# A change to a kernel

A Trainium2 kernel in raw Bass. Each change is traced through the code before it is run; then its result is given, and at the end why.

## The inputs

From the reference program:

~~~python
kernel_name = 'mk_vit_tower_postln_d2_tok_img768_r4_590d81'
~~~

The reference program's inputs, by name, type and shape:

~~~text
x: float32 [32, 96, 96, 3]
L0_tok_W_proj: float32 [768, 192]
L0_tok_b_proj: float32 [192]
L0_tok_cls_token: float32 [1, 1, 192]
L0_tok_pos_embedding: float32 [37, 192]
L0_attn_U_Q: float32 [96, 192]
L0_attn_V_Q: float32 [192, 96]
L0_attn_U_K: float32 [96, 192]
L0_attn_V_K: float32 [192, 96]
L0_attn_U_V: float32 [96, 192]
L0_attn_V_V: float32 [192, 96]
L0_attn_bias_q: float32 [192]
L0_attn_bias_k: float32 [192]
L0_attn_bias_v: float32 [192]
L0_attn_M_U: float32 [16, 64]
L0_attn_M_V: float32 [64, 16]
L0_ffn_slots: float32 [64, 192]
L0_ffn_scale: float32 [64]
L0_ffn_fc1_weight: float32 [64, 192, 768]
L0_ffn_fc1_bias: float32 [64, 768]
L0_ffn_fc2_weight: float32 [64, 768, 192]
L0_ffn_fc2_bias: float32 [64, 192]
L0_ffn_norm_weight: float32 [192]
L1_attn_Wq: float32 [192, 384]
L1_attn_Wk: float32 [192, 384]
L1_attn_Wv: float32 [192, 192]
L1_attn_lambda_p: float32 [12, 1, 1]
L1_attn_Wo: float32 [192, 192]
L1_attn_bo: float32 [192]
L1_ffn_P: float32 [8, 192, 16]
L1_ffn_C: float32 [8, 64, 16]
L1_ffn_W1: float32 [8, 64, 16, 32]
L1_ffn_b1: float32 [8, 64, 32]
L1_ffn_W2: float32 [8, 64, 32, 16]
L1_ffn_b2: float32 [8, 64, 16]
L1_ffn_G1: float32 [128, 64]
L1_ffn_g1b: float32 [64]
L1_ffn_G2: float32 [64, 192]
L1_ffn_g2b: float32 [192]
~~~

## The kernel

This version passes the check below. Parts that the changes do not touch are left out, as marked.

~~~python
from contextlib import ExitStack
import concourse.bass as bass
from concourse import mybir
B, T, D = 32, 37, 192
NPATCH = T - 1
PD = 768
PC = PD // 128
NH, HD = 12, 16
HH = NH // 2
FH = D // 2
R0 = 96
RM = 64
SLOTS = 64
HID = 768
HC = HID // 128
PAIRS = B // 2
QP = 4
QB = 2 * QP
QUADS = PAIRS // QP
QT = QB * T
ROWS = 64 + T
GS = 4
GROUPS = SLOTS // GS
TOK = B * T
SEG, SR, SM, SH, SK, SG = 8, 16, 64, 32, 4, 64
CH = SM * SH // 128
TC = 396
TP = 3 * TC
TT = 10
TZ = TT * 128
PARTS = 3
ZR = 6 * SR + PARTS
# ... lines 33 to 36 left out
def tower(nc, io):
# ... lines 38 to 42 left out
    ds = bass.ds
# ... lines 44 to 48 left out
    def nth(step, per, n):
        return step * per + n
# ... lines 51 to 53 left out
    with ExitStack() as ctx:
        def sb(name, shape, dt=f32):
            return ctx.enter_context(nc.sbuf_tensor(name, shape, dt))
        def sem(name):
# ... lines 58 to 66 stand in the diff
                n *= x
            words = n // (2 if dt == bf16 else 1)
            ap = home[0:rows, at:at + words]
            if dt != f32:
                ap = ap.bitcast(dt)
            names = "abcde"[:len(shape)]
            kw = {c: x for c, x in zip(names, shape)}
            return ap.rearrange(f"p ({' '.join(names)}) -> p {' '.join(names)}", **kw)
        class Tenants:
            def __init__(self, home, at=0):
                self.home, self.at = home, at
            def __call__(self, shape, dt=f32):
                ap = tenant(self.home, shape[0], self.at, shape[1:], dt)
# ... lines 80 to 82 left out
                self.at += n // (2 if dt == bf16 else 1)
                assert self.at <= self.home.shape[1], (self.at, self.home.shape)
                return ap
# ... lines 86 to 96 stand in the diff
        w_v1 = late([FH, 2, D])
        w_o1 = late([FH, 2, D])
        gate_parts = tenant(stream, 128, 0, [PARTS, 4, TZ], bf16)
        zs = tenant(stream, ZR, PARTS * 4 * TZ // 2, [SEG, TP], bf16)
        ws = tenant(early, PARTS * 32, 0, [2 * SEG, TP], bf16)
        ident = sb("ident", [128, 128])
        hmask = sb("hmask", [FH, HH])
        bmask = sb("bmask", [FH, FH])
        rowc = sb("rowc", [128, 6, D])
        embed_add = sb("embed_add", [128, D])
        lam = sb("lam", [128, NH])
        negh = sb("negh", [128, QP])
        prep = Tenants(early, PC * QB * T + PC * D + KH)
# ... lines 110 to 117 left out
        bias_qk = sb("bias_qk", [FH, 2, 2])
        mixer = prep([FH, FH])
        u_qm = prep([R0, D])
        middle = sb("middle", [128, PARTS * 4 * 64 + SM // 8 * 64])
# ... lines 122 to 126 left out
        b2s = w([128, PARTS, 4, 128], bf16)
        gate_sel = w([PARTS * 32, SM // 8, 128], bf16)
        bias_qm = sb("bias_qm", [FH, 2])
        bias_km = sb("bias_km", [FH, 2, HH])
        slots = prep([SLOTS, D])
        slot_scale = sb("slot_scale", [SLOTS, 1])
        slot_n = sb("slot_n", [SLOTS, 4])
        slot_dir = prep([SLOTS, D])
        slots_t = sb("slots_t", [FH, 2, SLOTS])
        slot_sel = sb("slot_sel", [GS, 128])
        out1_b = sb("out1_b", [SG, 1])
        h1_all = sb("h1_all", [128, PAIRS, D])
        h3_all = h1_all
        combine_all = sb("combine_all", [128, PAIRS, ROWS])
        work = sb("work", [128, WORK])
        w = Tenants(work)
        v_blk = w([128, QB, HH, 2 * (HD + 1)])
        probs = w([128, 2, HH, 2, 64])
# ... lines 145 to 158 left out
        h_t = w([FH, 2, QB, T])
        q_t = w([FH, 2, 2, QB * T])
        sq = tenant(work, 128, w.at, [QP, D])
        shifted = w([128, 2, NH, T])
        turned = w.at
        probs_t = w([128, 2, HH, ROWS])
        tok_t = w([FH, QP, 2, ROWS])
        xn = w([128, QP, D])
        tok = attn
        r = Tenants(work, turned)
        cw2 = r([128, QP, SLOTS])
        dw = r([128, QP, T])
        dw2 = r([128, QP, T])
        disp = r([128, QP, SLOTS])
        ce = r([128, QP, SLOTS])
        de = r([128, QP, T])
# ... lines 175 to 181 stand in the diff
        moe_end = w.at
        w = Tenants(work)
        w2 = w([128, CH, SEG, 32])
        act_out = w([128, 4, TC])
        gated = tenant(work, 128, w.at, [8, TC])
        w.at += 4 * TC
        z = w([128, TZ])
        z_left = w([128, TP])
        z_parts = w([128, PARTS, TP], bf16)
        mlp_out = w([128, 2, TC])
        w = Tenants(work, CH * SEG * 32)
        scored = w([128, 2, 2, SEG, SM + SK])
        z_tile = w([128, 2, 128])
        top8 = w([128, 2, SEG, 8])
        top4 = w([128, 2, SEG, 8])
        top_e = w([128, 2, SEG, SK])
        gate_sum = w([128, 2, 2, SEG])
        assert w.at <= CH * SEG * 32 + 8 * TC
        w = Tenants(early)
        y2 = w([128, PAIRS, D])
        x3_t = w([FH, 2, B, T])
        comb_r = w([128, QP, ROWS])
        w = Tenants(work, CH * SEG * 32 + 8 * TC + TZ)
        gate_e = w([128, 2, SEG * SM])
        gate = w([128, 2, SEG * SM])
        gate_left = w([128, 2, SEG * SM])
        P = ctx.enter_context(nc.psum_tensor("P", [128, 8, 512], f32))
# ... lines 209 to 221 left out
        s_consts = sem("s_consts_set")
# ... lines 223 to 248 left out
        s_y = sem("s_slot_inputs")
        s_yt = sem("s_slot_inputs_taken")
        s_keep = sem("s_h1_kept")
        SMALL_LOADS = [
# ... lines 253 to 255 left out
            (slot_sel, "slot_sel"), (out1_b, "out1_b")]
        SMALL = 16 * len(SMALL_LOADS)
        def pe_turn(pe, L, it, src, ready, per, past=0):
# ... lines 259 to 266 left out
        def take_turned(eng, copy, L, it, g, dst):
            eng.wait_ge(L["h_turned"], nth(it, 2, g + 1))
            src = P[0:FH, 4 + g, :].rearrange("p (j k e r) -> p j k e r", j=2, k=2, e=2)
            for j in range(2):
                copy(dst[:, :, 4 * g + 2 * j:4 * g + 2 * j + 2, :], src[:, j, :, :, 0:T]).then_inc(L["h_t"], 1)
# ... lines 272 to 282 left out
        def pe_v(pe, L, it, maps, w_v):
            if maps == 2:
                pe.wait_ge(L["k_ready_a"], nth(it, HH * maps, HH))
                pe.wait_ge(L["k_ready_v"], nth(it, HH * maps, HH))
            for b in range(QB):
                for e in range(2):
                    for kc in range(2):
                        mm = pe.matmul(P[64 * e:64 * e + T, v_bank(maps) + b // 4, (b % 4) * FH:(b % 4 + 1) * FH],
                                       h_t[:, kc, b, :], w_v[:, kc, e * FH:(e + 1) * FH],
                                       start=(kc == 0), stop=(kc == 1), skip_group_check=True)
                if b % 4 == 3:
                    mm.then_inc(L["v_made"], 1)
        def pe_scores(pe, L, it, maps, u, k_heads):
            j, m = u // maps, u % maps
            if u == 0:
                pe.wait_ge(L["q_ready"], nth(it, 2 * maps, 2 * maps))
                pe.wait_ge(L["k_ready_a"], nth(it, HH * maps, HH * maps))
                pe.wait_ge(L["k_ready_v"], nth(it, HH * maps, HH * maps))
            if u >= 2:
                pe.wait_ge(L["shifted"], nth(it, QP * maps, u - 1))
            for e in range(2):
                b = 2 * j + e
                for mc in range(2):
                    mm = pe.matmul(P[64 * e:64 * e + T, u % 2, mc * HH * T:(mc + 1) * HH * T],
                                   q_t[:, m, mc, b * T:(b + 1) * T], k_heads[:, m, mc, b, :, :],
                                   start=True, stop=True, skip_group_check=True)
            mm.then_inc(L["scores"], 1)
        def pe_turn_probs(pe, L, it, maps, u):
# ... lines 311 to 313 left out
            for hp in range(HH):
# ... lines 315 to 317 left out
        def pe_mix(pe, L, it, maps, u):
# ... lines 319 to 324 left out
            for e in range(2):
                for hp in range(HH):
                    w2 = 2 * (HD + 1)
                    mm = pe.matmul(P[64 * e:64 * e + T, 2 + u % 2, hp * w2:(hp + 1) * w2],
                                   probs_t[0:ROWS, u % 2, hp, 64 * e:64 * e + T], v_blk[0:ROWS, 2 * j + e, hp, :],
                                   start=True, stop=True, skip_group_check=True)
            mm.then_inc(L["mixed"], 1)
        def pe_attention(pe, L, it, maps, k_heads, after_first=None, before_turn=None, beside_mix=None):
# ... lines 333 to 346 left out
        def act_q(act, L, it, maps, which, bias, k_heads):
            for m in which:
# ... lines 349 to 353 left out
                for h in range(HH):
# ... lines 355 to 357 left out
        def dve_k(dve, L, it, maps, which, bias, k_heads):
            for m in which:
                dve.wait_ge(L["k_made"], nth(it, 2 * maps, 2 * m + 2))
                for h in range(HH):
                    src = P[0:FH, 4 * m + 3, 0:QT].rearrange("p (b t) -> p b t", t=T)
                    if bias is None:
                        ins = dve.tensor_scalar(k_heads[:, m, 1, :, h, :], src, hmask[:, h:h + 1], None, ALU.mult)
                    else:
                        ins = dve.tensor_scalar(k_heads[:, m, 1, :, h, :], src, hmask[:, h:h + 1],
                                                bias_km[:, 1, h:h + 1], ALU.mult, ALU.add)
                    ins.then_inc(L["k_ready_v"], 1)
        def dve_v(dve, L, it, maps, bias):
            for half in range(2):
                dve.wait_ge(L["v_made"], nth(it, 2, half + 1))
                for e in range(2):
                    rows = slice(64 * e, 64 * e + T)
                    src = P[rows, v_bank(maps) + half, 0:4 * FH].rearrange("p (b h d) -> p b h d", b=4, d=HD)
                    dst = v_blk[rows, 4 * half:4 * half + 4, :, e * (HD + 1):e * (HD + 1) + HD]
                    if bias:
                        add = spread(rowc[rows, 3, 0:FH].rearrange("p (h d) -> p h d", d=HD), 1, 4)
                        ins = dve.tensor_tensor(dst, src, add, ALU.add)
                    else:
                        ins = dve.tensor_copy(dst, src)
                    ins.then_inc(L["v_ready"], 1)
# ... lines 382 to 400 left out
        def act_attention(act, L, it, maps, after_first=None):
# ... lines 402 to 431 left out
        def dve_attention(dve, L, it, maps, between=None):
# ... lines 433 to 449 left out
        def take_rows(act, it, turned, taken, bank):
            for g in range(2):
                act.wait_ge(turned, nth(it, 2, g + 1))
                act.copy(tok_t[:, 2 * g:2 * g + 2, :, :].rearrange("p j k t -> p (j k t)"),
                         P[0:FH, bank + g, 0:4 * ROWS]).then_inc(taken, 1)
        def dve_ln(dve, L, it, src, dst):
            ln_moments(dve, L, it, src)
            ln_scale(dve, L, it, src, dst)
# ... lines 458 to 464 left out
        def ln_scale(dve, L, it, src, dst):
            dve.wait_ge(L["rstd"], nth(it, 1, 1))
            for j in range(QP):
                dve.tensor_scalar(dst[0:ROWS, j, :], src[0:ROWS, j, :], mv[0:ROWS, j, 0:1], rstd[0:ROWS, j:j + 1],
                                  ALU.subtract, ALU.mult).then_inc(L["h_out"], 1)
        def pool_rstd(pool, L, it):
            settle(pool, L["mv"], nth(it, QP, QP))
            pool.tensor_scalar(var_e[0:ROWS, :], mv[0:ROWS, :, 1], EPS, None, ALU.add).then_inc(L["var"], 1)
            pool.wait_ge(L["var"], nth(it, 1, 1))
            pool.tensor_tensor(rstd[0:ROWS, :], var_e[0:ROWS, :], negh[0:ROWS, :], ALU.pow).then_inc(L["rstd"], 1)
        fc2_b = sb("fc2_b", [GS, 2, D])
        w = Tenants(stream, PARTS * 4 * TZ // 2 + ZW)
        z_proj = w([FH, 2, 128])
        out1_w = w([128, 2, SG])
        out2_w = w([SG, D])
        w = Tenants(early, SEG * TP)
        score_w = w([128, SEG * SM])
# ... lines 482 to 484 left out
        split_out = w([128, PARTS, 512], bf16)
        out_t = tenant(combine_all[:, :, :].rearrange("p a b -> p (a b)"), SG, 0, [TP])
        y_dram = dram("y_dram", [SLOTS, B, D], f32)
        w1_dram = dram("w1_dram", [PARTS, 128, SM * SH], bf16)
        b1_dram = dram("b1_dram", [PARTS, 128, 128], bf16)
        z_dram = dram("z_dram", [PARTS, 128, TP], bf16)
        s_late2 = sem("s_mlp_weights_loaded")
        s_fc1 = [sem("s_fc1_even"), sem("s_fc1_odd")]
        s_fc2 = [sem("s_fc2_even"), sem("s_fc2_odd")]
        s_yr = sem("s_slot_inputs_staged")
# ... lines 495 to 546 left out
        s_ug = sem("s_unit_gated")
        s_u2 = sem("s_unit_summed")
        s_ac = sem("s_segments_taken")
        s_o1 = sem("s_out1_made")
# ... lines 551 to 559 stand in the diff
                sp.dma_start(fc2[:, g], io["fc2"][g]).then_inc(s_fc2[g], 16)
                sp.dma_start(fc2_b[:, g, :], io["fc2_b"][g]).then_inc(s_fc2[g], 16)
        def moe_sync(sp):
            def store(g, u):
                sp.dma_start(y_dram.rearrange("s b d -> (s b) d")[ds(g * 128, 128), :], y_out[:, u, :]).then_inc(s_yd[u], 16)
            with sp.Fori(1, GROUPS // 2) as it:
                for u in range(2):
# ... lines 567 to 569 left out
                    sp.dma_start(fc2[:, u], io["fc2"][it * 2 + u]).then_inc(s_fc2[u], 16)
                    sp.dma_start(fc2_b[:, u, :], io["fc2_b"][it * 2 + u]).then_inc(s_fc2[u], 16)
# ... lines 572 to 576 left out
            for dst, name in ((w_q1, "w_q1"), (w_k1, "w_k1"), (w_v1, "w_v1"), (w_o1, "w_o1")):
                sp.dma_start(dst, io[name]).then_inc(s_late, 16)
            for u in range(2):
                sp.wait_ge(s_yd[u], 16 + 16 * (GROUPS // 2))
            for e in range(2):
                sp.dma_start(y2[64 * e:64 * e + SLOTS, :, :],
                             y_dram.rearrange("s (p e) d -> e s p d", e=2)[e]).then_inc(s_y2, 16)
            for dst, name in ((z_proj, "z_proj"), (out1_w, "out1_w"), (out2_w, "out2_w"),
                              (score_w, "score_w")):
                sp.dma_start(dst, io[name]).then_inc(s_late2, 16)
            sp.wait_ge(s_split_out, 16 * 5)
            w1v = w1_dram.rearrange("n (s r) c -> n r s c", r=SR)
            for k, part in enumerate((0, 0, 0, 1, 1, 2)):
                sp.dma_start(w1s[SR * k:SR * (k + 1), :, :], w1v[part]).then_inc(s_w1s, 16)
            b1v = b1_dram.rearrange("n (o s a) c -> n o s (a c)", o=1, s=SEG)
            for part in range(PARTS):
                sp.dma_start(w1s[6 * SR + part:6 * SR + part + 1, :, :], b1v[part]).then_inc(s_w1s, 16)
# ... lines 594 to 607 stand in the diff
                        mm = pe.transpose(P[:, 4 + c // 3, (c % 3) * 128:(c % 3 + 1) * 128],
                                          hidden[:, u, c // 3, (c % 3) * 128:(c % 3 + 1) * 128], ident[:, :])
                    mm.then_inc(s_hp, 1)
                    pe.wait_ge(s_ht, nth(it, 2, u + 1))
                    pe.wait_ge(s_fc2[u], nth(it, 32, 32))
                    pe.matmul(P[:, 6 + u, 0:D], slot_sel[:, :], fc2_b[:, u, :],
                              start=True, stop=False, skip_group_check=True)
                    for c in range(HC):
                        for j in range(GS):
                            mm = pe.matmul(P[32 * j:32 * j + B, 6 + u, 0:D], hidden_t[:, u, c, B * j:B * (j + 1)],
                                           fc2[:, u, c, j, :], start=False, stop=(c == HC - 1), skip_group_check=True)
                    mm.then_inc(s_fo, 1)
        def moe_act(act):
# ... lines 621 to 628 stand in the diff
            with dve.Fori(0, GROUPS // 2) as it:
                for u in range(2):
                    dve.wait_ge(s_hp, nth(it, 2, u + 1))
# ... lines 632 to 636 left out
        def split_pool(pool):
            def parts(rows, cols, out, base):
                src, left = split_in[0:rows, 0:cols], split_left[0:rows, 0:cols]
# ... lines 640 to 648 left out
            for n in range(4):
                pool.dma_start(split_in[:, :], io["w1"][:, n * 512:(n + 1) * 512]).then_inc(s_split_in, 16)
# ... lines 651 to 655 left out
            pool.dma_start(split_in[:, 0:128], io["b1"]).then_inc(s_split_in, 16)
# ... lines 657 to 660 left out
            pool.dma_start(split_in[:, :], io["b2"]).then_inc(s_split_in, 16)
            pool.wait_ge(s_split_in, 16 * 6)
            parts(128, 512, b2s[:, :, :, :].rearrange("p n s r -> p n (s r)"), 20)
            for n in range(2):
                pool.dma_start(split_in[0:PARTS * 32, :], io["gate_sel"][:, n]).then_inc(s_split_in, 16)
                pool.wait_ge(s_split_in, 16 * (7 + n))
                pool.tensor_copy(gate_sel[:, 4 * n:4 * n + 4, :].rearrange("p c m -> p (c m)"),
                                 split_in[0:PARTS * 32, :]).then_inc(s_split, 1)
# ... lines 669 to 675 left out
        def l1_pe(pe):
            def combine(quad, j):
                pe.wait_ge(s_cr, nth(quad, 1, 1))
                pe.matmul(P[0:ROWS, 2 + j % 2, MIX:MIX + D], comb_r[:, j, :],
                          y2[:, ds(quad * QP + j, 1), :].rearrange("p a d -> p (a d)"),
                          start=True, stop=True, skip_group_check=True).then_inc(s_mix, 1)
# ... lines 682 to 690 left out
            def step(it, first, last):
# ... lines 692 to 704 left out
                for j in range(QP):
                    pe.wait_ge(s_att, nth(it, 2, j // 2 + 1))
                    for kc in range(2):
                        mm = pe.matmul(P[0:ROWS, 4 + j // 2, (j % 2) * D:(j % 2 + 1) * D], tok_t[:, j, kc, :], w_o1[:, kc, :],
                                       start=(kc == 0), stop=(kc == 1), skip_group_check=True)
# ... lines 710 to 721 left out
        def l1_dve(dve):
            def combined(quad, j):
                dve.wait_ge(s_mix, nth(quad, QP, j + 1))
                dve.tensor_tensor(xn[0:ROWS, j:j + 1, :], P[0:ROWS, 2 + j % 2, MIX:MIX + D].unsqueeze(1),
                                  h1_all[0:ROWS, ds(quad * QP + j, 1), :], ALU.add).then_inc(L0["resid"], 1)
# ... lines 727 to 729 left out
            def step(it, first, last):
# ... lines 731 to 741 left out
                if not last:
                    def scale():
                        dve.wait_ge(s_hb, nth(it, 1, 1))
                        ln_scale(dve, L0, it + (QUADS + 1), xn, h_in)
                    between.update({k + 2: lambda k=k: combined(it + 1, k) for k in range(QP)})
                    between[6] = lambda: ln_moments(dve, L0, it + (QUADS + 1), xn)
# ... lines 748 to 760 left out
            ln_moments(dve, L0, QUADS, xn)
            ln_scale(dve, L0, QUADS, xn, h_in)
# ... lines 763 to 766 left out
        def take_x3(eng, copy, quad, g):
            eng.wait_ge(LO["h_turned"], nth(quad, 2, g + 1))
            src = P[0:FH, 4 + g, :].rearrange("p (j k e r) -> p j k e r", j=2, k=2, e=2)
            for j in range(2):
                copy(x3_t[:, :, ds(quad * QB + (4 * g + 2 * j), 2), :], src[:, j, :, :, 0:T]).then_inc(LO["h_t"], 1)
        def l1_act(act):
            def step(it, first, last):
                act_q(act, L1, it, 2, (1,), None, k_heads1)
                act_attention(act, L1, it, 2, None if first else lambda: take_x3(act, act.copy, it - 1, 0))
                if not last:
                    take_turned(act, act.copy, L1, it + 1, 0, h_t)
# ... lines 778 to 781 left out
            take_turned(act, act.copy, L1, 0, 0, h_t)
            act_q(act, L1, 0, 2, (0,), None, k_heads1)
            steps(act, step)
            take_x3(act, act.copy, QUADS - 1, 0)
        def l1_pool(pool):
            def stage(quad):
                pool.tensor_copy(comb_r[:, :, :], combine_all[:, ds(quad * QP, QP), :]).then_inc(s_cr, 1)
            def step(it, first, last):
# ... lines 790 to 795 left out
                pool.tensor_tensor(h3_all[0:ROWS, ds(it * QP, QP), :], h_out[0:ROWS, :, :],
# ... lines 797 to 801 left out
        def prep_pe(pe):
# ... lines 803 to 817 left out
            for kc in range(2):
                mm = pe.transpose(P[0:FH, 5, kc * SLOTS:(kc + 1) * SLOTS], slot_dir[:, kc * FH:(kc + 1) * FH],
                                  ident[0:SLOTS, 0:SLOTS])
            mm.then_inc(s_prep_pe, 1)
        def prep_dve(dve):
            dve.memset(P[:, :, :], 0.0).then_inc(s_psum0, 1)
            dve.memset(negh[:, :], -0.5).then_inc(s_consts, 1)
# ... lines 825 to 831 stand in the diff
            dve.wait_ge(s_small, SMALL)
            dve.tensor_tensor(embed_add[:, :], rowc[:, 0, :], rowc[:, 1, :], ALU.add).then_inc(s_prep_misc, 1)
            dve.tensor_tensor(bias_km[:, :, :], spread(bias_qk[:, 1, :], 2, HH), spread(hmask[:, :], 1, 2),
                              ALU.mult).then_inc(s_prep_misc, 1)
# ... lines 836 to 849 left out
            dve.tensor_scalar(slot_dir[:, :], slots[:, :], slot_n[:, 3:4], None, ALU.mult).then_inc(s_slot_dir, 1)
            dve.wait_ge(s_prep_pe, 5)
            dve.tensor_copy(slots_t[:, :, :], P[0:FH, 5, 0:2 * SLOTS].rearrange("p (k s) -> p k s", k=2)).then_inc(s_prep_misc, 1)
# ... lines 853 to 859 stand in the diff
        def l0_steps(eng, step):
            with eng.Fori(0, QUADS - 1) as it:
                step(it, False)
            step(QUADS - 1, True)
        def embed(pe, quad):
            pe.wait_ge(s_patches, nth(quad, 16, 16))
            for j in range(QP):
                for e in range(2):
                    for c in range(PC):
                        mm = pe.matmul(P[64 * e:64 * e + T, 2 + j // 2, (j % 2) * D:(j % 2 + 1) * D],
                                       patches[:, c, 2 * j + e, :], w_patch[:, c, :],
                                       start=(c == 0), stop=(c == PC - 1), skip_group_check=True)
# ... lines 872 to 878 stand in the diff
            def step(it, last):
                def slot_inputs_taken():
                    pe.wait_ge(s_yt, nth(it, 2, 2))
# ... lines 882 to 886 left out
                for j in range(QP):
                    pe.wait_ge(s_tokt, nth(it, 2, j // 2 + 1))
                    for kc in range(2):
                        mm = pe.matmul(P[0:ROWS, 6, j * SLOTS:(j + 1) * SLOTS], tok_t[:, j, kc, :], slots_t[:, kc, :],
                                       start=(kc == 0), stop=(kc == 1), skip_group_check=True)
                mm.then_inc(s_lg, 1)
                for j in range(QP):
                    for e in range(2):
                        for kc in range(2):
                            mm = pe.matmul(P[64 * e:64 * e + SLOTS, 7, j * T:(j + 1) * T], slots_t[:, kc, :],
                                           tok_t[:, j, kc, 64 * e:64 * e + T],
                                           start=(kc == 0), stop=(kc == 1), skip_group_check=True)
# ... lines 899 to 902 left out
                for j in range(QP):
                    for e in range(2):
                        r = slice(64 * e, 64 * e + SLOTS)
                        mm = pe.matmul(P[64 * e:64 * e + T, 4, j * SLOTS:(j + 1) * SLOTS], dw[r, j, :], ident[r, r],
                                       start=True, stop=True, skip_group_check=True)
# ... lines 908 to 911 left out
                if not last:
                    pe_v(pe, L0, it + 1, 1, w_v0)
                    pe.wait_ge(L0["k_ready_a"], nth(it, HH, 2 * HH))
# ... lines 915 to 933 stand in the diff
            def embedded(quad):
                for g in range(2):
                    dve.wait_ge(s_emb, nth(quad, QP, 2 * g + 2))
# ... lines 937 to 939 left out
            def step(it, last):
# ... lines 941 to 951 left out
                for j in range(QP):
                    dve.scalar_tensor_tensor(xn[0:ROWS, j, :], h_out[0:ROWS, j, :], norms[0:ROWS, 2, j:j + 1],
                                             rowc[0:ROWS, 2, :], ALU.mult, ALU.mult).then_inc(s_xn, 1)
                for j in range(QP):
                    dve.wait_ge(s_xn, nth(it, QP, j + 1))
                    dve.tensor_tensor_reduce(sq[0:ROWS, j, :], xn[0:ROWS, j, :], xn[0:ROWS, j, :], 1.0, 0.0,
                                             ALU.mult, ALU.add, norms[0:ROWS, 3, j:j + 1]).then_inc(s_n2, 1)
                dve.wait_ge(s_tn, nth(it, 1, 1))
                for j in range(QP):
                    dve.tensor_scalar(tok[0:ROWS, j, :], xn[0:ROWS, j, :], small[0:ROWS, 1, j:j + 1], None,
# ... lines 962 to 964 left out
                lg = P[0:ROWS, 6, 0:QP * SLOTS].rearrange("p (j s) -> p j s", j=QP)
# ... lines 966 to 971 left out
                dve.tensor_tensor(cw2[0:ROWS, :, :], lg, spread(rmx[0:ROWS, 0, :], 2, SLOTS), ALU.subtract).then_inc(s_cd, 1)
# ... lines 973 to 985 left out
                for e in range(2):
                    r = slice(64 * e, 64 * e + T)
                    dve.tensor_tensor(cw[r, :, e * SLOTS:(e + 1) * SLOTS], ce[r, :, :], spread(rmx[r, 2, :], 2, SLOTS),
# ... lines 989 to 992 left out
                    dve_k(dve, L0, it + 1, 1, (0,), bias_km, k_heads0)
                dve.wait_ge(s_dp, nth(it, 1, 1))
                dve.tensor_copy(disp[0:ROWS, :, :], P[0:ROWS, 4, 0:QP * SLOTS].rearrange("p (j s) -> p j s", j=QP)).then_inc(s_dt, 1)
# ... lines 996 to 1002 stand in the diff
            dve_v(dve, L0, 0, 1, True)
# ... lines 1004 to 1010 stand in the diff
                act.wait_ge(s_cd, nth(it, 11, 3))
                act.activation(ce[0:ROWS, :, :], cw2[0:ROWS, :, :], ACT.Exp).then_inc(s_ce, 1)
                act.wait_ge(s_cd, nth(it, 11, 4))
                act.activation(de[:, :, :], dw2[:, :, :], ACT.Exp).then_inc(s_ce, 1)
                if not last:
                    take_turned(act, act.copy, L0, it + 1, 0, h_t)
                if not last:
                    act_q(act, L0, it + 1, 1, (0,), bias_qm, k_heads0)
                act.wait_ge(s_cp, nth(it, 1, 1))
# ... lines 1020 to 1026 stand in the diff
        def l0_pool(pool):
            with pool.Fori(0, QUADS) as it:
                pool_rstd(pool, L0, it)
                settle(pool, s_ssq, nth(it, QP, QP))
# ... lines 1031 to 1038 left out
                pool.tensor_copy(h1_all[0:ROWS, ds(it * QP, QP), :], h_out[0:ROWS, :, :]).then_inc(s_keep, 1)
        def l0_sync(sp):
            sp.dma_start(w_patch[:, :, :], io["w_patch"]).then_inc(s_wpatch, 16)
            sp.dma_start(patches[:, :, :, :], io["patches"][0]).then_inc(s_patches, 16)
# ... lines 1043 to 1048 left out
            for dst, name in SMALL_LOADS:
                sp.dma_start(dst[:], io[name]).then_inc(s_small, 16)
            moe_sync_first(sp)
            with sp.Fori(1, QUADS) as it:
                sp.wait_ge(s_emb, it * QP)
                sp.dma_start(patches[:, :, :, :], io["patches"][it]).then_inc(s_patches, 16)
# ... lines 1055 to 1059 left out
        STACKED = 16 * 4 * PARTS
        PRODUCTS = [(0, 0), (0, 1), (1, 0), (0, 2), (1, 1), (2, 0)]
        def mlp_sync(sp):
            sp.wait_ge(LO["h_t"], QP + QP * QUADS)
            sp.wait_ge(s_h3, QUADS)
            sp.dma_start(w2[:, :, :, :], io["w2"]).then_inc(s_w2, 16)
# ... lines 1066 to 1069 left out
            for k, part in enumerate((0, 1, 2, 0, 1, 0)):
                sp.dma_start(zs[SR * k:SR * (k + 1), :, :], zv[part]).then_inc(s_zs, 16)
            for n in range(3):
# ... lines 1073 to 1077 left out
                for part in range(PARTS):
                    for q in range(4):
                        dst = ws[32 * part:32 * (part + 1), :, n * TC:(n + 1) * TC]
                        sp.dma_start(dst.rearrange("p (s q) t -> p q s t", q=4)[:, q],
                                     gate_parts[32 * q:32 * (q + 1), part, :, n * TC:(n + 1) * TC]).then_inc(s_ws, 16)
# ... lines 1083 to 1086 left out
        def mlp_pe(pe):
# ... lines 1088 to 1116 left out
            with pe.Fori(0, 3) as it:
                pe.wait_ge(s_ws, nth(it, STACKED, STACKED))
                def hidden_rows(n):
# ... lines 1120 to 1125 left out
                    pe.matmul(P[:, n % 3, 0:TC], w1s[:, seg, i * 128:(i + 1) * 128], zs[:, seg, ds(it * TC, TC)],
                              start=True, stop=True).then_inc(s_u1, 1)
                def gate_rows(n):
# ... lines 1129 to 1132 left out
                    pe.matmul(P[:, 3 + n % 3, 0:TC], gate_sel[:, c, :], ws[:, 2 * seg + hh, ds(it * TC, TC)],
                              start=True, stop=True).then_inc(s_bc, 1)
                def last_bias(sq):
                    pe.wait_ge(s_ac, nth(it, 2, sq + 1))
                    for sg in (2 * sq, 2 * sq + 1):
                        for k, (g, b) in enumerate(PRODUCTS):
                            pe.matmul(P[:, 6 + sq, 0:TC], b2s[:, b, sg, :], gate_parts[:, g, sg, ds(it * TC, TC)],
                                      start=(sg == 2 * sq and k == 0), stop=False, skip_group_check=True)
                def expert_out(n):
# ... lines 1142 to 1144 left out
                    pe.matmul(P[32 * j:32 * j + 32, 6 + sq, 0:TC], w2[:, i, seg, :], gated[:, n % 8, :],
                              start=False, stop=(hh == 1 and c == CH // 2 - 1), skip_group_check=True).then_inc(s_u2, 1)
# ... lines 1147 to 1159 left out
                for sq in range(2):
                    mm = pe.matmul(P[0:SG, 0, 0:TC], out1_w[:, sq, :], mlp_out[:, sq, :], start=(sq == 0), stop=(sq == 1))
                mm.then_inc(s_o1, 1)
        def mlp_act(act):
            act.wait_ge(LO["h_out"], QP * QUADS)
            for n, (at, cols) in enumerate(CHUNKS):
                act.wait_ge(s_z, n + 1)
                act.copy(z[:, at:at + cols], P[:, n, 0:cols]).then_inc(s_zc, 1)
            act.wait_ge(s_zc, 3)
            act.wait_ge(s_set, 1)
            def stage_tiles(pair):
                for u in range(2):
                    act.copy(z_tile[:, u, :], z[:, ds(pair * 256 + u * 128, 128)]).then_inc(s_zt, 1)
            def take_scores(pair):
                for u in range(2):
                    act.wait_ge(s_sc, nth(pair, 2, u + 1))
                    act.copy(scored[:, u, 0, :, 0:SM], P[:, 4 + u, :].rearrange("p (s m) -> p s m", m=SM)).then_inc(s_sr, 1)
            def step(it, last):
# ... lines 1178 to 1187 left out
                for u in range(2):
                    act.wait_ge(s_gt, nth(it, 2, u + 1))
                    act.copy(gate_parts[:, 0, :, ds(it * 256 + u * 128, 128)],
                             P[:, 6 + u, :].rearrange("p (s t) -> p s t", s=4)).then_inc(s_g0, 1)
                for u in range(2):
                    act.wait_ge(s_gl, nth(it, 2, u + 1))
                    act.copy(gate_parts[:, 1, :, ds(it * 256 + u * 128, 128)],
# ... lines 1195 to 1199 left out
            with act.Fori(0, 3) as it:
                for n in range(NU):
# ... lines 1202 to 1205 left out
                    if n == NU // 2 + 7:
                        act.wait_ge(s_u2, nth(it, NU, NU // 2))
                        act.copy(mlp_out[:, 0, :], P[:, 6, 0:TC]).then_inc(s_ac, 1)
                act.wait_ge(s_u2, nth(it, NU, NU))
                act.copy(mlp_out[:, 1, :], P[:, 7, 0:TC]).then_inc(s_ac, 1)
                act.wait_ge(s_o1, nth(it, 1, 1))
                act.activation(out_t[:, ds(it * TC, TC)], P[0:SG, 0, 0:TC], ACT.Gelu_apprx_tanh,
                               bias=out1_b[:, 0:1]).then_inc(s_ot, 1)
        def mlp_dve(dve):
            dve.wait_ge(LO["h_out"], QP * QUADS)
            dve.memset(z[:, TOK:TZ], 0.0).then_inc(s_zb, 1)
            dve.wait_ge(LO["h_t"], QP + QP * QUADS)
            dve.wait_ge(s_h3, QUADS)
            for u in range(2):
                dve.memset(scored[:, u, 0, :, SM:SM + SK], LOW).then_inc(s_zb, 1)
                dve.memset(top4[:, u, :, SK:2 * SK], LOW).then_inc(s_zb, 1)
            dve.memset(zs[6 * SR:ZR, :, :], 1.0).then_inc(s_set, 1)
            dve.wait_ge(s_zb, 1)
            dve.wait_ge(s_zc, 3)
            dve.tensor_copy(z_parts[:, 0, :], z[:, 0:TP]).then_inc(s_zp, 1)
            dve.wait_ge(s_zp, 1)
            dve.tensor_tensor(z_left[:, :], z[:, 0:TP], z_parts[:, 0, :], ALU.subtract).then_inc(s_zp, 1)
# ... lines 1228 to 1232 left out
            with dve.Fori(0, TT // 2) as it:
                for u in range(2):
                    settle(dve, s_sr, nth(it, 2, u + 1))
                    for s in range(SEG):
                        mx = dve.max(top8[:, u, s, :], scored[:, u, 0, s, 0:SM])
# ... lines 1238 to 1240 left out
                    dve.tensor_tensor(top_e[:, u, :, :], top8[:, u, :, 0:SK], top8[:, u, :, 0:1].to_broadcast([128, SEG, SK]),
# ... lines 1242 to 1246 left out
                for u in range(2):
# ... lines 1248 to 1258 left out
                    dve.tensor_tensor(g, g, spread(gate_sum[:, u, 1, :], 2, SM), ALU.mult).then_inc(s_gate, 1)
                for u in range(2):
                    dve.wait_ge(s_g0, nth(it, 2, u + 1))
                    dve.tensor_tensor(gate_left[:, u, :].rearrange("p (s t) -> p s t", s=4),
                                      P[:, 6 + u, :].rearrange("p (s t) -> p s t", s=4),
                                      gate_parts[:, 0, :, ds(it * 256 + u * 128, 128)], ALU.subtract).then_inc(s_gl, 1)
# ... lines 1265 to 1272 left out
        def mlp_pool(pool):
            pool.wait_ge(s_zd, 16)
            with pool.Fori(0, TT // 2) as it:
                for u in range(2):
                    pool.wait_ge(s_mx, nth(it, 2, u + 1))
                    pool.tensor_tensor(gate_e[:, u, :].rearrange("p (s m) -> p s m", m=SM), scored[:, u, 0, :, 0:SM],
                                       top8[:, u, :, 0:1].to_broadcast([128, SEG, SM]), ALU.subtract).then_inc(s_sh, 1)
# ... lines 1280 to 1285 left out
        def last_pe(pe):
            for q in range(QUADS):
# ... lines 1288 to 1291 left out
                for j in range(QP):
                    for e in range(2):
                        b = q * QB + 2 * j + e
                        mm = pe.matmul(P[64 * e:64 * e + T, 2 + 2 * (q % 2) + j // 2, (j % 2) * D:(j % 2 + 1) * D],
                                       out_t[:, b * T:(b + 1) * T], out2_w[:, :], start=True, stop=True,
                                       skip_group_check=True)
# ... lines 1298 to 1369 left out
def layout(x, np, **w):
# ... lines 1371 to 1413 left out
    fc1 = np.zeros((GROUPS, FH + 1, 2, GS, HID), f)
# ... lines 1415 to 1445 left out
def kernel(**inputs):
# ... lines 1447 to 1451 left out
    arrays, io = {}, {}
    for name, a in layout(np=_np, **inputs).items():
        a = _np.ascontiguousarray(a)
        arrays[f"in_{name}_dram"] = a
        io[name] = nc.dram_tensor(f"in_{name}_dram", a.shape, _mybir.dt.from_np(a.dtype), kind="ExternalInput").ap()
    io["out"] = nc.dram_tensor("out_0_dram", (B, T, D), _mybir.dt.float32, kind="ExternalOutput").ap()
# ... lines 1458 to 1460 left out
~~~

## The check

Each version is built for the chip and then run in the instruction-level simulator with its race detector on. The run must end, and the outputs must be finite and agree with the reference within bounds. A version can fail by a data race, a semaphore race, a deadlock, NaN or inf, wrong values, a read of memory that it has not written, or a refusal by the build. The simulator fills memory that was never written with NaN and refuses most reads of bytes that still belong to an earlier tile. The race detector takes semaphore waits and drains, with what follows from them, as order. Queue order serves between TensorE's matmuls and transposes, except in the row-tile case below; on another engine it does not order a compute instruction's write after an earlier compute instruction's read, whatever the distance. It also counts as data races, when nothing orders them, two engines on one PSUM bank and 32-partition quadrant, reads included; two matmuls from different row tiles of one tiling mode into one bank and quadrant; and two Pool instructions in which different Q7 cores both read or both write the same 16 partitions, the cores being counted from each operand's start partition. A wait on an engine's compute instruction covers its earlier compute instructions. Most reads of SBUF or PSUM bytes last written under another tensor's name are refused, padding included.

## Change 1, to the kernel above

~~~diff
--- before.py
+++ after.py
@@ -58,9 +58,13 @@
             return ctx.enter_context(nc.semaphore(name))
         def dram(name, shape, dt):
             return nc.dram_tensor(name, shape, dt, kind="Internal").ap()
-        EXPERT, KH, ZW = 2 * GS * HID, 2 * QB * HH * T, SEG * TP // 2
+        TALL, SHORT = GS * HID, GS * HID // 2
+        FC2 = HC * GS * D
+        KH, ZW = 2 * QB * HH * T, SEG * TP // 2
+        W1_WORDS = SEG * SM * SH // 2
+        W1_AT = PARTS * 4 * TZ // 2 + ZW + 2 * 128 + 2 * SG + D
         early = sb("early", [128, PC * QB * T + PC * D + KH + 2 * SLOTS * B])
-        stream = sb("stream", [128, 2 * EXPERT + 2 * HC * GS * D])
+        stream = sb("stream", [128, W1_AT + W1_WORDS])
         def tenant(home, rows, at, shape, dt=f32):
             n = 1
             for x in shape:
@@ -86,11 +90,14 @@
         patches = tenant(early, 128, 0, [PC, QB, T])
         w_patch = tenant(early, 128, PC * QB * T, [PC, D])
         k_heads0 = tenant(early, FH, PC * QB * T + PC * D, [1, 2, QB, HH, T])
-        y_t = tenant(early, FH + 1, PC * QB * T + PC * D + KH, [2, SLOTS, B])
-        fc1 = tenant(stream, FH + 1, 0, [2, 2, GS, HID])
-        fc2 = tenant(stream, 128, 2 * EXPERT, [2, HC, GS, D])
+        y_tall = tenant(early, 128, PC * QB * T + PC * D + KH, [SLOTS, B])
+        y_short = tenant(early, 128, PC * QB * T + PC * D + KH + SLOTS * B, [SLOTS // 2, B])
+        fc1_tall = tenant(stream, 128, 0, [2, GS, HID])
+        fc1_short = tenant(stream, 128, 2 * TALL, [2, GS // 2, HID])
+        fc2 = tenant(stream, 128, 2 * (TALL + SHORT), [2, HC, GS, D])
+        fc1_b = tenant(stream, GS, 2 * (TALL + SHORT + FC2), [2, HID])
         k_heads1 = tenant(stream, FH, 0, [2, 2, QB, HH, T])
-        w1s = tenant(stream, ZR, 2 * EXPERT + 2 * HC * GS * D - SEG * SM * SH // 2, [SEG, SM * SH], bf16)
+        w1s = tenant(stream, ZR, W1_AT, [SEG, SM * SH], bf16)
         late = Tenants(stream, KH * 2)
         w_q1 = late([FH, 2, 2 * D])
         w_k1 = late([FH, 2, 2 * D])
@@ -175,7 +182,8 @@
         assert r.at <= turned + 2 * HH * ROWS
         cw = sb("cw", [128, QP, 2 * SLOTS])
         w = Tenants(work, shared)
-        y_ring = w([FH + 1, 2, 2, GS * B])
+        tall_ring = w([128, 2, GS * B])
+        short_ring = w([128, 2, GS // 2 * B])
         hidden = w([128, 2, 2, HID // 2])
         hidden_t = w([128, 2, HC, 128])
         y_out = w([128, 2, D])
@@ -551,9 +559,15 @@
         s_ot = sem("s_out1_active")
         s_o2 = sem("s_out2_made")
         s_out = [sem("s_out_stored_even"), sem("s_out_stored_odd")]
+        TALL_2 = 128 - FH
         def load_fc1(sp, u, g):
-            sp.dma_start(fc1[0:FH, u], io["fc1"][g, 0:FH]).then_inc(s_fc1[u], 16)
-            sp.dma_start(fc1[FH:FH + 1, u], io["fc1"][g, FH:FH + 1]).then_inc(s_fc1[u], 16)
+            w = io["fc1"][g]
+            sp.dma_start(fc1_tall[0:FH, u], w[0:FH, 0]).then_inc(s_fc1[u], 16)
+            sp.dma_start(fc1_tall[FH:128, u], w[0:TALL_2, 1]).then_inc(s_fc1[u], 16)
+            for e in range(2):
+                sp.dma_start(fc1_short[64 * e:64 * e + 64, u],
+                             w[TALL_2:FH, 1].rearrange("p (j e) h -> e p j h", e=2)[e]).then_inc(s_fc1[u], 16)
+            sp.dma_start(fc1_b[:, u, :], w[FH:FH + 1, 0].rearrange("o j h -> (o j) h")).then_inc(s_fc1[u], 16)
         def moe_sync_first(sp):
             for g in range(2):
                 load_fc1(sp, g, g)
@@ -594,14 +608,24 @@
         def moe_pe(pe):
             with pe.Fori(0, GROUPS // 2) as it:
                 for u in range(2):
-                    pe.wait_ge(s_fc1[u], nth(it, 32, 32))
-                    pe.wait_ge(s_yr, nth(it, 2, u + 1))
+                    pe.wait_ge(s_fc1[u], nth(it, 80, 80))
                     for n in range(2):
-                        for kc in range(2):
-                            for j in range(GS):
-                                mm = pe.matmul(P[32 * j:32 * j + B, 2 * u + n, 0:HID // 2], y_ring[:, kc, u, B * j:B * (j + 1)],
-                                               fc1[:, u, kc, j, n * (HID // 2):(n + 1) * (HID // 2)],
-                                               start=(kc == 0), stop=(kc == 1), skip_group_check=True)
+                        pe.matmul(P[:, 2 * u + n, 0:HID // 2], slot_sel[:, :], fc1_b[:, u, n * (HID // 2):(n + 1) * (HID // 2)],
+                                  start=True, stop=False, skip_group_check=True)
+                    pe.wait_ge(s_yr, nth(it, 4, 2 * u + 2))
+                    for n in range(2):
+                        for j in range(GS):
+                            pe.matmul(P[32 * j:32 * j + B, 2 * u + n, 0:HID // 2], tall_ring[:, u, B * j:B * (j + 1)],
+                                      fc1_tall[:, u, j, n * (HID // 2):(n + 1) * (HID // 2)],
+                                      start=False, stop=False, skip_group_check=True)
+                    for e in range(2):
+                        rows = slice(64 * e, 64 * e + 64)
+                        for n in range(2):
+                            for j in range(e, GS, 2):
+                                mm = pe.matmul(P[32 * j:32 * j + B, 2 * u + n, 0:HID // 2],
+                                               short_ring[rows, u, B * (j // 2):B * (j // 2 + 1)],
+                                               fc1_short[rows, u, j // 2, n * (HID // 2):(n + 1) * (HID // 2)],
+                                               start=False, stop=True, skip_group_check=True)
                     mm.then_inc(s_hid, 1)
                     pe.wait_ge(s_act, nth(it, 2, u + 1))
                     for c in range(HC):
@@ -621,8 +645,10 @@
             act.wait_ge(s_yt, 2 + 2 * QUADS)
             with act.Fori(0, GROUPS // 2) as it:
                 for u in range(2):
-                    act.copy(y_ring[:, :, u, :],
-                             y_t[:, :, ds(it * 2 * GS + u * GS, GS), :].rearrange("p k s b -> p k (s b)")).then_inc(s_yr, 1)
+                    act.copy(tall_ring[:, u, :],
+                             y_tall[:, ds(it * 2 * GS + u * GS, GS), :].rearrange("p s b -> p (s b)")).then_inc(s_yr, 1)
+                    act.copy(short_ring[:, u, :],
+                             y_short[:, ds(it * GS + u * (GS // 2), GS // 2), :].rearrange("p s b -> p (s b)")).then_inc(s_yr, 1)
                     act.wait_ge(s_hid, nth(it, 2, u + 1))
                     act.activation(hidden[:, u, :, :], P[:, 2 * u:2 * u + 2, 0:HID // 2], ACT.Gelu).then_inc(s_act, 1)
         def moe_dve(dve):
@@ -825,7 +851,6 @@
             dve.memset(v_blk[:, :, :, :], 0.0).then_inc(s_vz, 1)
             dve.memset(cw[:, :, :], 0.0).then_inc(s_consts, 1)
             dve.memset(probs[:, :, :, :, :], 0.0).then_inc(s_consts, 1)
-            dve.memset(y_t[FH:FH + 1, :, :, :], 1.0).then_inc(s_consts, 1)
             dve.wait_ge(s_vz, 1)
             dve.memset(v_blk[0:T, :, :, HD:HD + 1], 1.0).then_inc(s_consts, 1)
             dve.memset(v_blk[64:64 + T, :, :, 2 * HD + 1:2 * HD + 2], 1.0).then_inc(s_consts, 1)
@@ -853,7 +878,7 @@
         PREP_MISC = 7
         def prep_pool(pool):
             pool.wait_ge(s_slot_sum, 1)
-            pool.wait_ge(s_consts, 6)
+            pool.wait_ge(s_consts, 5)
             pool.tensor_scalar(slot_n[:, 1:2], slot_n[:, 0:1], TINY, None, ALU.max).then_inc(s_prep_pool, 1)
             pool.wait_ge(s_prep_pool, 1)
             pool.tensor_tensor(slot_n[:, 2:3], slot_n[:, 1:2], negh[0:SLOTS, 0:1], ALU.pow).then_inc(s_prep_pool, 1)
@@ -872,7 +897,7 @@
                 mm.then_inc(s_emb, 1)
         def l0_pe(pe):
             pe.wait_ge(s_prep_misc, PREP_MISC)
-            pe.wait_ge(s_consts, 6)
+            pe.wait_ge(s_consts, 5)
             def start(quad):
                 pe_turn(pe, L0, quad, h_in, s_hin, QP)
                 pe_qk(pe, L0, quad, (0,), w_q0, w_k0)
@@ -915,19 +940,27 @@
                     pe.wait_ge(L0["k_ready_v"], nth(it, HH, 2 * HH))
                 pe.wait_ge(s_dt, nth(it, 1, 1))
                 pe.wait_ge(s_ct, nth(it, 1, 1))
-                for kc in range(2):
-                    for e, j in [(e, j) for e in range(2) for j in range(QP)]:
-                        mm = pe.matmul(P[0:FH, 2 + kc + 2 * e, j * SLOTS:(j + 1) * SLOTS],
-                                       xn[64 * e:64 * e + T, j, kc * FH:(kc + 1) * FH], disp[64 * e:64 * e + T, j, :],
+                for e in range(2):
+                    rows = slice(64 * e, 64 * e + T)
+                    for j in range(QP):
+                        mm = pe.matmul(P[:, 2 + 2 * e, j * SLOTS:(j + 1) * SLOTS], xn[rows, j, 0:128], disp[rows, j, :],
                                        start=True, stop=True, skip_group_check=True)
-                    mm.then_inc(s_y, 1)
+                mm.then_inc(s_y, 1)
+                for e in range(2):
+                    rows = slice(64 * e, 64 * e + T)
+                    for j in range(QP):
+                        for p in range(2):
+                            mm = pe.matmul(P[64 * p:64 * p + 64, 3 + 2 * e, j * (SLOTS // 2):(j + 1) * (SLOTS // 2)],
+                                           xn[rows, j, 128:D], disp[rows, j, :].rearrange("t (s p) -> t p s", p=2)[:, p, :],
+                                           start=True, stop=True, skip_group_check=True)
+                mm.then_inc(s_y, 1)
             start(0)
             pe_v(pe, L0, 0, 1, w_v0)
             l0_steps(pe, step)
-        def take_y(copy, it, kc):
-            dst = y_t[0:FH, kc, :, ds(it * QB, QB)].rearrange("p s (j e) -> p e j s", e=2)
+        def take_y(copy, it, y, part, n):
+            dst = y[:, :, ds(it * QB, QB)].rearrange("p s (j e) -> p e j s", e=2)
             for e in range(2):
-                ins = copy(dst[:, e], P[0:FH, 2 + kc + 2 * e, 0:QP * SLOTS].rearrange("p (j s) -> p j s", j=QP))
+                ins = copy(dst[:, e], P[:, 2 + part + 2 * e, 0:QP * n].rearrange("p (j s) -> p j s", j=QP))
             ins.then_inc(s_yt, 1)
         def l0_dve(dve):
             dve.wait_ge(s_prep_misc, PREP_MISC)
@@ -996,7 +1029,7 @@
                 if not last:
                     dve_v(dve, L0, it + 1, 1, True)
                 dve.wait_ge(s_y, nth(it, 2, 1))
-                take_y(dve.tensor_copy, it, 0)
+                take_y(dve.tensor_copy, it, y_tall, 0, SLOTS)
             embedded(0)
             take_turned(dve, dve.tensor_copy, L0, 0, 1, h_t)
             dve_k(dve, L0, 0, 1, (0,), bias_km, k_heads0)
@@ -1004,7 +1037,7 @@
             l0_steps(dve, step)
         def l0_act(act):
             act.wait_ge(s_prep_misc, PREP_MISC)
-            act.wait_ge(s_consts, 6)
+            act.wait_ge(s_consts, 5)
             def step(it, last):
                 act_attention(act, L0, it, 1)
                 take_rows(act, it, s_tokp, s_tokt, 4)
@@ -1020,7 +1053,7 @@
                 act.copy(combine_all[:, ds(it * QP, QP), :],
                          P[:, 5, 0:QP * ROWS].rearrange("p (j t) -> p j t", j=QP)).then_inc(s_ct, 1)
                 act.wait_ge(s_y, nth(it, 2, 2))
-                take_y(act.copy, it, 1)
+                take_y(act.copy, it, y_short, 1, SLOTS // 2)
             take_turned(act, act.copy, L0, 0, 0, h_t)
             act_q(act, L0, 0, 1, (0,), bias_qm, k_heads0)
             l0_steps(act, step)
~~~

### Trace

1. Hunks in order.
 - Sizes: `EXPERT` goes; `TALL`, `SHORT`, `FC2`, `W1_AT` and `W1_WORDS` arrive, and `stream` is resized.
 - `y_t` becomes `y_tall` and `y_short`; `fc1` becomes `fc1_tall`, `fc1_short` and `fc1_b`; `fc2` and `w1s` move.
 - `y_ring` becomes `tall_ring` and `short_ring` in `work`.
 - `load_fc1` issues five DMAs on `s_fc1[u]`.
 - `moe_pe`: bias matmul, then tall and short matmuls into banks `2u+n`; `s_yr` rises 4 per trip.
 - `moe_act`: two ring copies per `u`.
 - `prep_dve`: the ones memset goes, and three waits on `s_consts` drop to 5.
 - `l0_pe` and `take_y`: slot inputs in 128-row and 2×64-row form, in banks 2 to 5.

2. Layout of `stream`, in words. `TALL` is 3072, `SHORT` 1536 and `FC2` 4608.
 - `fc1_tall` 0..6144, `fc1_short` 6144..9216, `fc2` 9216..18432, `fc1_b` 18432..19968.
 - `W1_AT` = 7680 + 4752 + 256 + 128 + 192 = 13008, exactly where `out2_w` ends. `w1s` takes 8192 words, to 21200, the new size; the old size was 21504.
 - Every tenant fits, and SBUF use falls.

3. Do the late weights now hit something still being read? `late` starts at 7104 and ends at 9408, so `w_o1` (9024..9408) now covers 192 words of `fc2[:, 0]`. Before, this area was all `fc1`. Lines 572 to 576 are left out. However, `store` belongs to `moe_sync`, the printed lines after the `w_q1 ... w_o1` loads hold no store, and `sp.wait_ge(s_yd[u], 16 + 16 * (GROUPS // 2))` comes next. The last stores are therefore issued before the late loads, and a store of `y_out` needs the final group's output, which follows its `fc2` matmuls. The printed structure points to an order; the wait itself is unseen.

4. The loads. `io["fc1"]` is (GROUPS, 97, 2, GS, HID), with feature kc·96+p.
 - `w[0:FH, 0]` fills rows 0..95, and `w[0:32, 1]` fills rows 96..127 with features 96..127.
 - `w[32:96, 1]` has 64 rows for features 128..191; "p (j e) h -> e p j h" puts slot 2j+e on rows 64e.
 - The bias source is [1, 4, 768] viewed as [4, 768], matching `fc1_b[:, u, :]`.
 - Five DMAs give 80, and `nth(it, 80, 80)` gives 80, 400 (it=4) and 640 (it=7). The counts agree.

 The old code added row `FH` of both kc halves, and the new one takes kc 0 only. Whether kc 1 is zero there is in left-out lines of `layout`; the array starts as `np.zeros`, consistent with a bias stored once.

5. Slot inputs in `l0_pe`. Tall: K=37 rows at 64e, M=128, N=64, to bank 2+2e, columns up to 256. Short: M=64 at partitions 64p, N=32, moving `disp` with step 2, to bank 3+2e, columns up to 128. Slot 2s+p thus lands on rows 64p at index s. Could different row tiles meet in one bank? Bank 2 or 3 takes only e=0 here, and 4 or 5 only e=1, as the index `2 + 2 * e` fixes. Bank 4's earlier `dw` matmuls used both row tiles, but `pe.wait_ge(s_dt, ...)` stands between. Bank 5's combine output is taken before `s_ct`. Partitions 96..127 are newly written; earlier readers of rows 64..101 already cover quadrants 2 and 3 in one instruction, so the existing waits order them.

6. Taking. The first `s_y` sits on the last tall matmul, and the Trainium skill states that matmuls complete in program order, so DVE may read banks 2 and 4 at 1 while PE fills 3 and 5. ACT reads 3 and 5 at 2. `dst[:, e]` is [128, 4, 64] or [128, 4, 32], equal to the source. Four quads of 8 images write all 128 partitions and all 32 columns, so the rings read no unwritten byte. `y_tall` ends 2048 words past 6480 and `y_short` 1024 later, inside the old 4096. The prep tenants there are finished by the `PREP_MISC` waits before the first `take_y`.

7. Rings. Group 2it+u needs tall slots from 8it+4u and short indices from 4it+2u; the code has `it * 2 * GS + u * GS` and `it * GS + u * (GS // 2)`. ACT adds 2 to `s_yr` per u: 2, 4, then at it=7 30 and 32. `nth(it, 4, 2 * u + 2)` gives the same numbers. Overwriting `tall_ring[:, u]` next trip follows ACT's own `act.wait_ge(s_hid, ...)` for the preceding use.

8. The bias matmul now precedes the `s_yr` wait. What was lost? At it=0, u=0 it writes banks 0 and 1 after only `s_fc1`. In the printed lines these hold scores; their readers feed the probabilities, mix and finally `s_dt`, on which PE has waited. At u=1 it writes banks 2 and 3, last read by `take_y`; by then PE has passed `s_yr` ≥ 2, which ACT gives only after `s_yt` reached 10, DVE's copies included. In later trips PE passed `s_act` for the same u a trip earlier. No unordered access appears.

9. Accumulation. `slot_sel` [4, 128] with `start=True` writes all 128 partitions of bank 2u+n, setting the bits; tall and short follow with `start=False` and add. Short matmuls: e=0 has j=0,2 (quadrants 0 and 2), e=1 has j=1,3 (quadrants 1 and 3). The two 64-row tiles never share a quadrant in a bank: `range(e, GS, 2)` closes that. Bias (32-row), tall (128-row) and short (64-row) are different tiling modes. 384 columns fit a bank.

10. `s_consts`: negh, cw, probs and two `v_blk` ones make 5; the zero memset uses `s_vz`. The three changed waits read 5. Left-out waits on it cannot be judged.

11. `work`: rings shrink from 512 to 384 words, so `hidden`, `hidden_t`, `y_out` and `moe_end` move down by 128. What uses `moe_end` is left out. `hidden` now covers words the old ring already covered, written later than the ring was.

12. Weighing. Indices, counts, shapes and banks agree throughout. The riskiest new access is the early bias matmul into banks 2 and 3, closed by `pe.wait_ge(s_yr, nth(it, 4, 2 * u + 2))` at u=0 behind `act.wait_ge(s_yt, 2 + 2 * QUADS)`. The remaining doubt is the `w_o1`/`fc2` overlap and the `moe_end` shift, both resting on unseen lines; a data race would be the likeliest failure. A pass is expected.

Verdict before the run: it passes the check (chance of passing: 80 in 100).

### Result

The version passed the check. It also gave the right result on a Trainium2 chip.

## Why change 1 passed

A near version was refused by the build:

~~~text
AssertionError: ran out of SBUF while allocating tensor fc1_b (dt.float32[4, 2, 768]); need 6144B, have 1376B (base=227968, top=229344)
  line 1491, in kernel: tower(nc, io)
  line 483, in tower: fc1_b = sb("fc1_b", [GS, 2, HID])
  line 56, in sb: return ctx.enter_context(nc.sbuf_tensor(name, shape, dt))
~~~

From that version to this one:

~~~diff
--- before.py
+++ after.py
@@ -96,4 +96,5 @@
         fc1_short = tenant(stream, 128, 2 * TALL, [2, GS // 2, HID])
         fc2 = tenant(stream, 128, 2 * (TALL + SHORT), [2, HC, GS, D])
+        fc1_b = tenant(stream, GS, 2 * (TALL + SHORT + FC2), [2, HID])
         k_heads1 = tenant(stream, FH, 0, [2, 2, QB, HH, T])
         w1s = tenant(stream, ZR, W1_AT, [SEG, SM * SH], bf16)
@@ -481,5 +482,4 @@
             pool.tensor_tensor(rstd[0:ROWS, :], var_e[0:ROWS, :], negh[0:ROWS, :], ALU.pow).then_inc(L["rstd"], 1)
         fc2_b = sb("fc2_b", [GS, 2, D])
-        fc1_b = sb("fc1_b", [GS, 2, HID])
         w = Tenants(stream, PARTS * 4 * TZ // 2 + ZW)
         z_proj = w([FH, 2, 128])
~~~

The place most likely to break was room for `fc1_b`, the bias tile this change introduces. It has only `GS` = 4 rows, but it costs 2·768·4 = 6144 B of every partition, the figure in the message.

The near version declared it as `fc1_b = sb("fc1_b", [GS, 2, HID])`. The build refused it with 1376 B left, 4768 B short. Shrinking `stream` from 21504 to 21200 words saves only 1216 B, so it could not pay for the tile.

This version writes `fc1_b = tenant(stream, GS, 2 * (TALL + SHORT + FC2), [2, HID])`. The offset is 18432 words, right where `fc2` ends, and the end is 19968, below 21200. The space exists because `sb("stream", [128, W1_AT + W1_WORDS])` must hold `w1s`, 13008 to 21200, for the later phase. `fc1_b` therefore adds no allocation.

It shares bytes with `w1s` in turn. The `w1s` loads are issued after `sp.wait_ge(s_yd[u], 16 + 16 * (GROUPS // 2))`, so likely after the last bias matmul; the stores that raise `s_yd` are partly left out.

The deciding rule, that the allocation must fit between base 227968 and top 229344, comes from the message; the offsets come from the code.

The trace in hindsight. Step 2 decided it: `fc1_b` at 18432 to 19968 inside a 21200-word `stream`, with the total falling, recounts exactly. It did not say that a separate 6144 B tile would not fit, and step 12 named the early bias matmul as the riskiest access instead.

Steps 3, 4, 10 and 11 rested partly on left-out lines, and the claim in step 6 that the prep tenants are finished did too. The pass settles, for the simulator, the `w_o1`/`fc2` overlap of 192 words, the bias row stored in kc 0, and the shift of `moe_end` by 128 words. The separate chip run gave the right result.

To carry over. When a change adds a tile of few rows to a nearly full SBUF, count its bytes per partition against what is left, and if it is placed in a shared buffer, check its end against that buffer and the order against the next tenant of those bytes.
